# A change to a kernel

A Trainium2 kernel in raw Bass. Each change is traced through the code before it is run; then its result is given, and at the end why.

## The inputs

The reference program's inputs, by name, type and shape:

~~~text
L0_attn_x: float32 [8, 512, 128]
L0_attn_w_qkv: float32 [384, 128]
L0_attn_w_out: float32 [128, 128]
L0_ffn_ln1_g: float32 [128]
L0_ffn_ln1_b: float32 [128]
L0_ffn_ln2_g: float32 [128]
L0_ffn_ln2_b: float32 [128]
L0_ffn_w_qkv: float32 [128, 384]
L0_ffn_w_o: float32 [128, 128]
L0_ffn_w_gate: float32 [128, 8]
L0_ffn_w1: float32 [8, 128, 512]
L0_ffn_b1: float32 [8, 512]
L0_ffn_w2: float32 [8, 512, 128]
L0_ffn_b2: float32 [8, 128]
~~~

## The kernel

This version passes the check below. Parts that the changes do not touch are left out, as marked.

~~~python
from contextlib import ExitStack
import numpy as np
import concourse.bass as bass
from concourse import mybir
F32 = mybir.dt.float32
BF16 = mybir.dt.bfloat16
U32 = mybir.dt.uint32
I32 = mybir.dt.int32
ALU = mybir.AluOpType
ACT = mybir.ActivationFunctionType
AX_X = mybir.AxisListType.X
P = 128
B, T, C = 8, 512, 128
NT = T // P
H, HD = 16, 8
SCALE = float(HD) ** -0.5
EPS = 1e-5
E, F = 8, 512
FT = F // P
TOP = 2
NEG = -3e38
N = B * T
WEIGHT, PLACE = C, C + 1
ROW = C + 2
CHOICES = TOP * NT
BLK = 2 * P
BLT = BLK // P
BLOCKS = TOP * N // BLK + E
SEG = N + BLK
SEG_BLOCKS = N // BLK
SPARE = BLOCKS - TOP * N // BLK
TABLE_ROWS = E * SEG + SPARE * BLK
DEPTH = 8
W_DEPTH = 4
PACK_W1, PACK_W2, PACK_B1, PACK_B2 = 0, F, F + FT * C, F + FT * C + FT
PACK = PACK_B2 + C
LOCAL, CAUSAL = 0, 1
UNITS = 2 * B
GROUP = 4
GROUPS = H // GROUP
VW = 16
QUAD = 32
PARTS = 3
Q_SLOTS = (slice(0, 3), slice(3, 6, 2), slice(4, 5))
K_SLOTS = (slice(2, 5), slice(0, 6, 5), slice(1, 2))
SLOTS = 7
STACK_ROWS = SLOTS * HD
SHIFT_ROWS = tuple(d * SLOTS + SLOTS - 1 for d in range(2))
CHUNKS = {
# ... lines 50 to 52 left out
STEPS = {layer: GROUPS * len(CHUNKS[layer]) for layer in CHUNKS}
RING = 2 * GROUP
def max_banks(layer):
    out = []
    for g in range(GROUPS):
        for i in range(NT):
            first = max(0, i - 1) * P if layer == LOCAL else 0
            keys = (i + 1) * P - first
            heads = T // keys
            out += [(i, h, heads, first, keys) for h in range(g * GROUP, (g + 1) * GROUP, heads)]
    return out
BANKS = {layer: max_banks(layer) for layer in (LOCAL, CAUSAL)}
JOBS = {
    LOCAL: {0: ("v",), 1: ("xt",), 2: ("qk",), 3: ("t0", "t1"), 4: ("t2", "t3"), 5: ("on",), 6: ("shift", "out")},
    CAUSAL: {0: ("v",), 2: ("xt",), 3: ("qk",), 4: ("t0", "t1"), 5: ("t2", "t3"), 6: ("on",), 7: ("out",), 9: ("xf", "shift"),
             10: ("route",), 11: ("rank",)},
}
MAX_STEPS = {LOCAL: range(0, 6), CAUSAL: range(0, 9)}
SEGMENTS = [(-2, 0), (-1, 0), (0, 0), (1, 0), (2, 2), (6, 0), (7, 0), (8, 0), (9, 0), (10, 2), (14, 0), (15, 0), (16, 0)]
def floor0(n):
    return max(0, n) if isinstance(n, int) else n
class Iteration:
    def __init__(self, pair, rep):
        self.pair, self.parity, self.rep = pair, rep % 2, rep
        self.layer_now = self.layer(0)
        self.steps = STEPS[self.layer_now]
    def exists(self, off):
        return 0 <= self.rep + off < UNITS
    def layer(self, off):
        return LOCAL if self.rep + off < B else CAUSAL
    def unit(self, off):
        return self.pair * 2 + (self.parity + off)
    def batch(self, off):
        return self.unit(off) - (0 if self.layer(off) == LOCAL else B)
    def slot(self, off):
        return (self.parity + off) % 2
    def same_parity_before(self, off):
        return self.pair + (self.parity + off) // 2
    def before(self, off, local, causal):
        if self.layer(off) == LOCAL:
            return self.unit(off) * local
        return self.batch(off) * causal + B * local
    def jobs(self, step):
        return JOBS[self.layer_now].get(step, ())
    def banks_at(self, step):
        if not self.exists(1) or step not in MAX_STEPS[self.layer_now]:
            return range(0)
        n, steps = len(BANKS[self.layer(1)]), MAX_STEPS[self.layer_now]
        k = step - steps[0]
        return range(n * k // len(steps), n * (k + 1) // len(steps))
def build(nc, x, w_qkv1, w_out1, g1, b1, g2, b2, w_qkv2, w_o2, w_gate, w1, bias1, w2, bias2, out):
    ctx = ExitStack()
    with ctx:
        def sb(name, shape, dt=F32):
            return ctx.enter_context(nc.sbuf_tensor(name, shape, dt))
        def sem(name):
            return ctx.enter_context(nc.semaphore(name))
        tokens = sb("tokens", [P, B, NT, C])
        resid = sb("resid", [P, B, NT, C])
        pack = sb("pack", [P, E, PACK])
# ... lines 113 to 122 left out
        parts = [sb(f"parts_{s}", [P, PARTS, T], BF16) for s in "qk"]
        rest = [sb(f"rest_{s}", [P, T]) for s in "qk"]
# ... lines 125 to 133 left out
        o_norm = sb("o_norm", [P, NT, C])
# ... lines 135 to 174 left out
        wq1_raw, wo1_raw, bias1_raw = raw[:, 0:3, :], raw[:, 3, :], rest[1][0:E * FT, 0:C]
        hidden = probs
        def words(stack):
            return stack[:, :, :].rearrange("p h t -> p (h t)").bitcast(F32)
# ... lines 179 to 183 left out
        def bank(name):
            return ctx.enter_context(nc.psum_tensor(name, [P, T], F32))
# ... lines 186 to 188 left out
        misc = [bank(f"misc{i}") for i in range(2)]
        hidden_ps = score_ps + max_ps
        y_ps = o_ps
        scratch = nc.dram_tensor("parts_dram", (2, 2, H, STACK_ROWS, T), BF16, kind="Internal").ap()
        table = nc.dram_tensor("rows_dram", (TABLE_ROWS, ROW), F32, kind="Internal").ap()
        outputs = nc.dram_tensor("outputs_dram", (TOP * N, C), F32, kind="Internal").ap()
        attn_w = sem("attn_w")
        moe_w = sem("moe_w")
        tokens_in = sem("tokens_in")
        consts = sem("consts")
        zeroed = sem("zeroed")
        va_cleared = sem("va_cleared")
        pool_zeroed = sem("pool_zeroed")
# ... lines 202 to 206 left out
        h_ready = sem("h_ready")
        xt_ps, xt_sb = sem("xt_ps"), sem("xt_sb")
        q_ps, k_ps = sem("q_ps"), sem("k_ps")
        part0 = [sem(f"part0_{s}") for s in "qk"]
        rest_ready = [sem(f"rest_{s}_ready") for s in "qk"]
        part1 = [sem(f"part1_{s}") for s in "qk"]
        part2 = [sem(f"part2_{s}") for s in "qk"]
        stored = [sem(f"stored_{s}") for s in "qk"]
# ... lines 215 to 226 left out
        ont_ps, ont_sb = sem("ont_ps"), sem("ont_sb")
        proj_ps, y_ready = sem("proj_ps"), sem("y_ready")
        LN = {}
# ... lines 230 to 232 left out
        sum_ready = sem("sum_ready")
# ... lines 234 to 250 left out
        block_ps, biased, block_done = sem("block_ps"), sem("biased"), sem("block_done")
        y_out = [sem(f"y_out{i}") for i in range(DEPTH)]
        y_in = sem("y_in")
        pair_sum, final_sum = sem("pair_sum"), sem("final_sum")
        result_ready, result_out = sem("result_ready"), sem("result_out")
        ROUTE = ("vals", "idx", "idf", "eq0", "eq1", "sum", "w0")
        PLACING = ("at", "next", "own", "sum", "rows")
        PAIRS = FT // 2
        ATTN_LOADS = 16 * 10
        HALVES = 2
        MOE_LOADS = 16 * (2 + E)
        STEPS_ALL = B * (STEPS[LOCAL] + STEPS[CAUSAL])
        CHUNKS_ALL = GROUP * STEPS_ALL
        BANKS_ALL = B * (len(BANKS[LOCAL]) + len(BANKS[CAUSAL]))
        def chunks_before(it, off):
            return it.before(off, GROUP * STEPS[LOCAL], GROUP * STEPS[CAUSAL])
        def steps_before(it, off):
            return it.before(off, STEPS[LOCAL], STEPS[CAUSAL])
        def banks_before(it, off):
            return it.before(off, len(BANKS[LOCAL]), len(BANKS[CAUSAL]))
        dve_stands, pool_stands, sp_stands = sem("dve_stands"), sem("pool_stands"), sem("sp_stands")
        def run(eng, iteration):
            for first, pairs in SEGMENTS:
                if not pairs:
                    iteration(Iteration(first // 2, first))
                    continue
                with eng.Fori(first // 2, first // 2 + pairs) as pair:
                    iteration(Iteration(pair, first))
                    iteration(Iteration(pair, first + 1))
        def loads(turn, like, off, depth=DEPTH):
            return turn * (DEPTH // depth) + ((like % DEPTH - off) // depth + 1)
        def run_blocks(eng, stage):
            for n in range(DEPTH):
                stage(n, n, 0)
            with eng.Fori(1, BLOCKS // DEPTH) as turn:
                for i in range(DEPTH):
                    stage(turn * DEPTH + i, DEPTH + i, turn)
            for n in range(BLOCKS, BLOCKS + 2):
                stage(n, n, n // DEPTH)
        def run_rows(eng, row):
            row(0, (0, 1))
            with eng.Fori(1, B // HALVES - 1) as b:
                row(b, (0, b + 1))
            with eng.Fori(B // HALVES - 1, B - 1) as b:
                row(b, (1, b + 1))
            row(B - 1, None)
        block = ctx.enter_context(nc.Block())
        @block.sync
        def _(sp):
            def by_slot(p, side):
                return scratch[p, side].rearrange("h (d s) t -> (h d) s t", s=SLOTS)
            def load_tokens(it, off):
                p = it.slot(off)
                sp.wait_ge(xt_ps, floor0(it.unit(off - 1)))
                sp.dma_start(h_in[p][:, :, :], x[it.batch(off)].rearrange("(t p) c -> p t c", p=P)).then_inc(h_loaded[p], 16)
            def store_parts(it, off):
                p = it.slot(off)
                for side, slots in ((0, Q_SLOTS), (1, K_SLOTS)):
                    sp.wait_ge(part2[side], it.unit(off + 1))
                    for g in range(GROUPS):
                        sp.wait_ge(qk_loaded[p][g], floor0(it.same_parity_before(off) * 32))
                    sp.sem_inc(sp_stands, 1)
                    for part in range(PARTS):
                        place = by_slot(p, side)[:, slots[part], :]
                        sp.dma_start(place, parts[side][:, part, :].unsqueeze(1).to_broadcast(place.shape)).then_inc(stored[side], 16)
            def load_group(it, off, g):
                p = it.slot(off)
                for side in range(2):
                    sp.wait_ge(stored[side], it.unit(off + 1) * (16 * PARTS))
                sp.sem_inc(sp_stands, 1)
                if it.exists(off - 2):
                    types = len(CHUNKS[it.layer(off - 2)])
                    sp.wait_ge(scores_ready, chunks_before(it, off - 2) + (g + 1) * types * GROUP)
                    sp.sem_inc(sp_stands, 1)
                heads = slice(g * GROUP, (g + 1) * GROUP)
                for side, stack in ((0, q_st[p]), (1, k_st[p])):
                    sp.dma_start(stack[0:STACK_ROWS, heads, :], scratch[p, side, heads].rearrange("h r t -> r h t")).then_inc(qk_loaded[p][g], 16)
            def write_shift(it, off):
                p = it.slot(off)
                sp.wait_ge(lo_ready, it.unit(off + 1))
                for g in range(GROUPS):
                    sp.wait_ge(qk_loaded[p][g], (it.same_parity_before(off) + 1) * 32)
                for row, shift in zip(SHIFT_ROWS, (shift_hi, shift_lo)):
                    sp.dma_start(q_st[p][row:row + 1, :, :], shift[:, :]).then_inc(shift_in[p], 16)
            def iteration(it):
                if it.exists(2) and it.layer(2) == LOCAL:
                    load_tokens(it, 2)
                if it.exists(0) and it.layer(0) == LOCAL:
                    e = it.unit(0)
                    sp.dma_start(pack[:, e, PACK_W2:PACK_B1].rearrange("p (f c) -> p f c", c=C),
                                 w2[e].rearrange("(f p) c -> p f c", p=P)).then_inc(moe_w, 16)
                    share = table.rearrange("(n p r) c -> n p r c", n=B, p=P)
                    sp.dma_start(share[it.unit(0)], spare_row.unsqueeze(1).to_broadcast([P, TABLE_ROWS // (B * P), ROW])
                                 ).then_inc(spared, 16)
                if it.exists(2):
                    store_parts(it, 2)
                    for g in range(GROUPS - 1):
                        load_group(it, 2, g)
                if it.exists(1):
                    write_shift(it, 1)
                if it.exists(2):
                    load_group(it, 2, GROUPS - 1)
            sp.wait_ge(consts, 1)
            for p in range(2):
                for side, constant in ((0, zeros_b), (1, ones_b)):
                    sp.dma_start(by_slot(p, side)[:, SLOTS - 1, :], constant).then_inc(shift_rows, 16)
            sp.wait_ge(shift_rows, 64)
            sp.wait_ge(zeroed, 2)
            sp.wait_ge(pool_zeroed, 2)
            sp.wait_ge(consts, 4)
            run(sp, iteration)
            sp.wait_ge(setup_sb, 1)
            sp.wait_ge(moe_w, MOE_LOADS)
            sp.wait_ge(scores_ready, CHUNKS_ALL)
            sp.wait_ge(planned, 1)
            sp.wait_ge(rows_out, B * CHOICES * 16)
            def stage(n, like, turn):
                if like >= BLOCKS:
                    return
                i, w = like % DEPTH, like % W_DEPTH
                if like >= DEPTH:
                    sp.wait_ge(y_out[i], turn * (BLT * 16))
                    sp.sem_inc(sp_stands, 1)
                first = nc.values_load(block_row[0:1, bass.ds(n, 1)], engines=[mybir.EngineType.SP], min_val=0,
                                       max_val=TABLE_ROWS - BLK)
                sp.dma_start(block_x[i], table[bass.ds(first, BLK), :].rearrange("(t p) c -> p t c", p=P)).then_inc(x_in[i], 16)
                if like >= W_DEPTH:
                    sp.wait_ge(block_done, n - (W_DEPTH - 1))
                    sp.sem_inc(sp_stands, 1)
                expert = nc.values_load(block_expert[0:1, bass.ds(n, 1)], engines=[mybir.EngineType.SP], min_val=0, max_val=E - 1)
                sp.dma_start(block_w[w], pack[:, bass.ds(expert, 1), :].rearrange("p e w -> p (e w)")).then_inc(w_in[w], 16)
            run_blocks(sp, stage)
            for done in y_out:
# ... lines 384 to 392 left out
        def _(pool):
# ... lines 394 to 415 left out
            nc.gpsimd.memset(tri_b[:, :], 1.0)
            nc.gpsimd.memset(not_after[:, :, :], 1.0).then_inc(consts, 1)
            nc.gpsimd.iota(next_row[:, :], pattern=[[SEG, E]], base=0, channel_multiplier=0, allow_small_or_imprecise_dtypes=True)
            nc.gpsimd.iota(block_from[:, :, :], pattern=[[SEG, E], [BLK, SEG_BLOCKS]], base=0, channel_multiplier=0,
# ... lines 420 to 422 left out
            nc.gpsimd.iota(places[:, :, :, :], pattern=[[T, B], [N, TOP], [P, NT]], base=0, channel_multiplier=1)
            pool.wait_ge(consts, 5)
            nc.gpsimd.affine_select(out=tri_b[:, :], in_=tri_b[:, :], compare_op=ALU.is_ge, fill=0.0, base=-1,
                                    pattern=[[1, P]], channel_multiplier=-1)
            nc.gpsimd.affine_select(out=not_after[:, :, :], in_=not_after[:, :, :], compare_op=ALU.is_ge, fill=0.0, base=0,
                                    pattern=[[1, E], [-1, E]], channel_multiplier=0).then_inc(consts, 1)
            def send(b, j):
                if j == 0:
                    pool.wait_ge(placing, (b + 1) * len(PLACING))
                    pool.wait_ge(rows_copied, b + 1)
                    pool.wait_ge(rows_ready, b + 1)
                    pool.wait_ge(spared, B * 16)
                    pool.sem_inc(pool_stands, 1)
                nc.gpsimd.indirect_dma_start(out=table[:, :], out_offset=bass.IndirectOffsetOnAxis(ap=row_at[:, j:j + 1], axis=0),
                                             in_=rows[:, j // NT, j % NT, :], in_offset=None, bounds_check=TABLE_ROWS - 1,
                                             oob_is_err=False).then_inc(rows_out, 16)
            def root(kind, n):
                pool.wait_ge(LN[kind][2], n + 1)
                _, _, var_eps, rstd = norm_sb[kind]
                nc.gpsimd.tensor_tensor(rstd[:, :], var_eps[:, :], neg_half[:, :], ALU.pow).then_inc(LN[kind][3], 1)
            def iteration(it):
                types = len(CHUNKS[it.layer_now])
                for k in range(it.steps):
                    def roots():
                        if k == (0 if it.layer_now == LOCAL else 1) and it.exists(2) and it.layer(2) == CAUSAL:
                            root("h", it.batch(2))
                        if "out" in it.jobs(k - 1) and it.exists(-1):
                            root("x1" if it.layer(-1) == LOCAL else "moe", it.batch(-1))
                    if not it.exists(0):
                        roots()
                    if it.exists(0):
                        chunk = CHUNKS[it.layer_now][k % types]
                        own = [col for _, _, _, col in chunk]
                        ahead = [col + P for _, _, n, col in chunk if it.layer_now == LOCAL and n > P]
                        for c in range(GROUP):
                            n = k * GROUP + c
                            if c == 2:
                                roots()
                            pool.wait_ge(exp_done, chunks_before(it, 0) + n + 1)
                            pool.sem_inc(pool_stands, 1)
                            for columns, sign in ((own, 1), (ahead, -1)):
                                if not columns:
                                    continue
                                step = columns[-1] - columns[0] or P
                                view = probs[:, n % RING, columns[0]:columns[-1] + P]
                                if len(columns) > 1:
                                    view = probs[:, n % RING, :].rearrange("p (n q) -> p n q", q=P)[
                                        :, columns[0] // P:columns[-1] // P + 1:step // P, :]
                                    pattern = [[0, len(columns)], [sign, P]]
                                else:
                                    pattern = [[sign, P]]
                                last = nc.gpsimd.affine_select(out=view, in_=view, compare_op=ALU.is_ge, fill=0.0, base=0,
                                                               pattern=pattern, channel_multiplier=-sign)
                            last.then_inc(masked, 1)
                    if "qk" in it.jobs(k - 1) and it.exists(2):
                        for side in range(2):
                            pool.wait_ge(part1[side], it.unit(3))
                            nc.gpsimd.tensor_tensor(parts[side][:, 2, :], rest[side][:, :], parts[side][:, 1, :],
                                                    ALU.subtract).then_inc(part2[side], 1)
                    if it.exists(-2) and it.layer(-2) == CAUSAL and k < NT:
                        for r in range(TOP):
                            send(it.batch(-2), k * TOP + r)
# ... lines 485 to 487 left out
            def stage(m, like, turn):
                if like < 2:
                    return
                n, i = m - 2, like % 2
                pool.wait_ge(block_done, n + 1)
                pool.sem_inc(pool_stands, 1)
                for t in range(BLT):
                    place = block_x[(like - 2) % DEPTH][:, t, PLACE:ROW].bitcast(U32)
                    nc.gpsimd.indirect_dma_start(out=outputs[:, :], out_offset=bass.IndirectOffsetOnAxis(ap=place, axis=0),
                                                 in_=block_y[i][:, t, :], in_offset=None, bounds_check=TOP * N - 1,
                                                 oob_is_err=False).then_inc(y_out[(like - 2) % DEPTH], 16)
            run_blocks(pool, stage)
            def both(half, b):
                pool.wait_ge(y_in, (half + 1) * 32)
                nc.gpsimd.tensor_tensor(tokens[:, b, :, :], tokens[:, b, :, :], second[:, b, :, :], ALU.add).then_inc(pair_sum, 1)
            def row(b, then):
                if then:
                    both(*then)
                root("final", b)
            both(0, 0)
            run_rows(pool, row)
        @block.scalar
        def _(act):
            act.dma_start(wq1_raw, w_qkv1.rearrange("(s o) c -> o s c", o=P)).then_inc(attn_w, 16)
            act.dma_start(wo1_raw, w_out1).then_inc(attn_w, 16)
            act.dma_start(bias1_raw, bias1.rearrange("e (f p) -> (e f) p", p=P)).then_inc(attn_w, 16)
            act.dma_start(wq_sb[1][:, :], w_qkv2).then_inc(attn_w, 16)
            act.dma_start(wo_sb[1][:, :], w_o2).then_inc(attn_w, 16)
            act.dma_start(wg_sb[:, :], w_gate).then_inc(attn_w, 16)
            for i, v in enumerate((g1, b1, g2, b2)):
                act.dma_start(norms[:, i:i + 1], v.unsqueeze(1)).then_inc(attn_w, 16)
            act.dma_start(tokens[:, :, :, :].rearrange("p b t c -> p (b t) c"),
                          x.rearrange("b (t p) c -> p (b t) c", p=P)).then_inc(tokens_in, 16)
            act.wait_ge(setup_ps, 2)
            nc.scalar.activation(wq_sb[0][:, :], misc[0][:, 0:3 * C], ACT.Copy)
            nc.scalar.activation(wo_sb[0][:, :], misc[1][:, 0:C], ACT.Copy)
            nc.scalar.activation(pack[:, :, PACK_B1:PACK_B2], misc[1][:, C:C + E * FT].rearrange("p (e f) -> p e f", f=FT),
                                 ACT.Copy).then_inc(setup_sb, 1)
            act.dma_start(pack[:, :, PACK_W1:PACK_W2], w1.rearrange("e d f -> d e f")).then_inc(moe_w, 16)
            act.dma_start(pack[:, :, PACK_B2:PACK], bias2.unsqueeze(0).to_broadcast([P, E, C])).then_inc(moe_w, 16)
            def copy_o(it, off, g):
                types = len(CHUNKS[it.layer(off)])
                act.wait_ge(pv_done, steps_before(it, off) + (g + 1) * types)
                act.wait_ge(ot_ps, floor0(it.unit(off - 1) * NT))
                nc.scalar.activation(o_t[it.slot(off)][:, g, :], o_ps[g % 2][:, :], ACT.Copy).then_inc(o_copied, 1)
            def take(it, k):
# ... lines 534 to 538 left out
                if "on" in it.jobs(k) and it.exists(-1):
                    act.wait_ge(ont_ps, it.unit(0))
                    act.wait_ge(proj_ps, floor0(it.unit(-1)))
                    if it.exists(-2) and it.layer(-2) == CAUSAL:
                        act.wait_ge(logits_ps, it.batch(-1))
                    nc.scalar.activation(o_norm_t[:, :], misc[0][:, :], ACT.Copy).then_inc(ont_sb, 1)
                if "xt" in it.jobs(k) and it.exists(2):
# ... lines 546 to 561 left out
                if it.exists(-1) and it.layer(-1) == CAUSAL:
                    if "xf" in it.jobs(k):
                        act.wait_ge(xf_ps, it.batch(0))
                        act.wait_ge(proj_ps, it.unit(0))
                        nc.scalar.activation(moe_in_t[:, :], misc[1][:, :], ACT.Identity, scale=norms[:, 2:3],
# ... lines 567 to 573 left out
            def iteration(it):
                types = len(CHUNKS[it.layer_now])
                for k in range(it.steps):
                    if not it.exists(0):
                        take(it, k)
                    if it.exists(0):
                        width = sum(n for _, _, n, _ in CHUNKS[it.layer_now][k % types])
                        for c in range(GROUP):
                            n = k * GROUP + c
                            if c == 2:
                                take(it, k)
                            act.wait_ge(scores_ready, chunks_before(it, 0) + n + 1)
                            act.wait_ge(pv_done, floor0(steps_before(it, 0) + (k - 1)))
                            nc.scalar.activation(probs[:, n % RING, 0:width], score_ps[n % 2][:, 0:width], ACT.Exp,
                                                 scale=SCALE).then_inc(exp_done, 1)
# ... lines 589 to 591 left out
            def stage(m, like, turn):
                if 1 <= like <= BLOCKS:
                    n, i, w = m - 1, (like - 1) % 2, (like - 1) % W_DEPTH
                    if like >= 3:
                        act.wait_ge(block_ps, n - 1)
                    for f in range(FT):
                        if f % 2 == 0:
                            act.wait_ge(hidden_filled, n * PAIRS + (f // 2 + 1))
                        nc.scalar.activation(hidden[:, i * FT + f, 0:BLK], hidden_ps[2 * i + f // 2][:, f % 2 * BLK:(f % 2 + 1) * BLK],
                                             ACT.Gelu_apprx_tanh, bias=block_w[w][:, PACK_B1 + f:PACK_B1 + f + 1]).then_inc(hidden_ready, 1)
                if like < BLOCKS:
                    act.wait_ge(bx_ps, m + 1)
                    if like >= 2:
                        act.wait_ge(hidden_filled, (m - 1) * PAIRS)
                    nc.scalar.activation(block_xt[like % 2], misc[like % 2][:, 0:BLK], ACT.Identity, scale=norms[:, 2:3],
                                         bias=norms[:, 3:4]).then_inc(bx_sb, 1)
            run_blocks(act, stage)
            def row(b, then):
                act.wait_ge(result_ready, b + 1)
                act.dma_start(out[b].rearrange("(t p) c -> p t c", p=P), tokens[:, b, :, :]).then_inc(result_out, 16)
            run_rows(act, row)
        @block.vector
        def _(dve):
# ... lines 615 to 621 left out
            def norm_stats(kind, n, source, ready):
                stats_done, mean_done, var_done, _ = LN[kind]
                stats, mean_var, var_eps, _ = norm_sb[kind]
                dve.wait_ge(ready, n)
                for t in range(NT):
                    last = nc.vector.bn_stats(stats[:, t, :], source[:, t, :])
                last.then_inc(stats_done, 1)
                dve.wait_ge(stats_done, n + 1)
                dve.sem_inc(dve_stands, 1)
                for t in range(NT):
                    last = nc.vector.bn_aggr(mean_var[:, t, :], stats[:, t, :])
                last.then_inc(mean_done, 1)
                dve.wait_ge(mean_done, n + 1)
                nc.vector.tensor_scalar(var_eps[:, :], mean_var[:, :, 1], EPS, None, ALU.add).then_inc(var_done, 1)
            def norm_apply(kind, n, source, target, ready):
                _, mean_var, _, rstd = norm_sb[kind]
                dve.wait_ge(LN[kind][3], n + 1)
                for t in range(NT):
                    last = nc.vector.tensor_scalar(target[:, t, :], source[:, t, :], mean_var[:, t, 0:1], rstd[:, t:t + 1],
                                                   ALU.subtract, ALU.mult)
                last.then_inc(ready, 1)
            def divide(it, t):
# ... lines 644 to 646 left out
                dve.wait_ge(ot_ps, n + 1)
                nc.vector.reciprocal(inv_sum[:, :].unsqueeze(2), o_view[:, :, HD:HD + 1]).then_inc(inv_ready, 1)
                dve.wait_ge(inv_ready, n + 1)
                dve.wait_ge(ont_ps, floor0(it.unit(-1)))
                if it.exists(-2):
                    if it.layer(-2) == LOCAL:
                        dve.wait_ge(x1_ready, it.batch(-1) if it.layer(-1) == LOCAL else B)
                    else:
                        dve.wait_ge(moe_in_ready, it.batch(-1))
                nc.vector.tensor_tensor(o_norm[:, t, :].rearrange("p (h d) -> p h d", d=HD), o_view[:, :, 0:HD],
                                        inv_sum[:, :].unsqueeze(2).to_broadcast([P, H, HD]), ALU.mult).then_inc(on_ready, 1)
            def finish(it):
                dve.wait_ge(proj_ps, it.unit(0))
                b = it.batch(-1)
                proj = misc[1][:, :].rearrange("p (t c) -> p t c", c=C)
                if it.layer(-1) == LOCAL:
                    dve.wait_ge(tokens_in, 16)
                    dve.wait_ge(x1_ready, b)
                    nc.vector.tensor_tensor(y[:, :, :], proj, tokens[:, b, :, :], ALU.add).then_inc(y_ready, 1)
                    dve.wait_ge(y_ready, it.unit(0))
                    norm_stats("x1", b, y, x1_ready)
                else:
                    dve.wait_ge(x1_ready, B)
                    dve.wait_ge(moe_in_ready, b)
                    dve.wait_ge(sum_ready, b)
                    nc.vector.tensor_tensor(y[:, :, :], proj, resid[:, b, :, :], ALU.add).then_inc(y_ready, 1)
                    dve.wait_ge(y_ready, it.unit(0))
                    dve.wait_ge(h_ready, b + 1)
                    nc.vector.tensor_tensor(resid[:, b, :, :], y[:, :, :], resid[:, b, :, :], ALU.add).then_inc(sum_ready, 1)
                    norm_stats("moe", b, y, moe_in_ready)
            def finish_norm(it):
                b = it.batch(-1)
                if it.layer(-1) == LOCAL:
                    norm_apply("x1", b, y, resid[:, b, :, :], x1_ready)
                else:
                    dve.wait_ge(xf_ps, floor0(b))
                    dve.wait_ge(rows_out, floor0(b * (CHOICES * 16)))
                    dve.wait_ge(spared, B * 16)
                    norm_apply("moe", b, y, rows[:, 0, :, 0:C], moe_in_ready)
            def route(it):
                b = it.batch(-1)
                done = {name: b * len(ROUTE) + (i + 1) for i, name in enumerate(ROUTE)}
                dve.wait_ge(routed, b * len(ROUTE))
                dve.wait_ge(logits_ps, b + 1)
                nc.vector.tensor_copy(logits[:, :, :].rearrange("p t e -> p (t e)"), misc[1][:, 0:NT * E]).then_inc(logits_sb, 1)
# ... lines 692 to 705 left out
                dve.wait_ge(ranked, b)
                dve.wait_ge(placing, b * len(PLACING))
                for r in range(TOP):
                    nc.vector.tensor_tensor(chosen[:, r * NT:(r + 1) * NT, :], expert_ids[:, :, :],
                                            top_idf[:, :, r:r + 1].to_broadcast([P, NT, E]), ALU.is_equal).then_inc(routed, 1)
            def place(it):
                b = it.batch(-1)
# ... lines 713 to 726 left out
            def weigh(it):
                b = it.batch(-1)
                done = {name: b * len(ROUTE) + (i + 1) for i, name in enumerate(ROUTE)}
                weight = [rows[:, r, :, WEIGHT:WEIGHT + 1].rearrange("p t c -> p (t c)") for r in range(TOP)]
                dve.wait_ge(gap_exped, b + 1)
                nc.vector.tensor_scalar(gap_sum[:, :], gap_exp[:, :], 1.0, None, ALU.add).then_inc(routed, 1)
                dve.wait_ge(routed, done["sum"])
                nc.vector.reciprocal(weight[0], gap_sum[:, :]).then_inc(routed, 1)
                for r in range(TOP):
                    nc.vector.tensor_copy(rows[:, r, :, PLACE:ROW].bitcast(U32).rearrange("p t c -> p (t c)"), places[:, b, r, :])
                dve.wait_ge(routed, done["w0"])
                nc.vector.tensor_tensor(weight[1], gap_exp[:, :], weight[0], ALU.mult).then_inc(rows_ready, 1)
            def norm_input(it, k):
                if it.exists(2) and it.layer(2) == CAUSAL:
                    b = it.batch(2)
                    if k == 0:
                        dve.wait_ge(x1_ready, b + 1)
                        norm_stats("h", b, resid[:, b, :, :], h_ready)
                    if k == 1:
                        dve.wait_ge(xt_ps, it.unit(1))
                        norm_apply("h", b, resid[:, b, :, :], h_in[it.slot(2)], h_ready)
# ... lines 748 to 784 left out
            def iteration(it):
                for k in range(it.steps):
                    if it.layer_now == LOCAL:
                        norm_input(it, k)
                    for n in it.banks_at(k):
                        i, h, heads, _, keys = BANKS[it.layer(1)][n]
                        p = it.slot(1)
                        dve.wait_ge(max_filled, banks_before(it, 1) + (n + 1))
                        dve.wait_ge(maxt_ps, floor0(it.unit(0)))
                        nc.vector.tensor_reduce(row_max[p][:, i, h:h + heads],
                                                max_ps[n % 2][:, :][:, 0:heads * keys].rearrange("p (h k) -> p h k", k=keys),
                                                AX_X, ALU.max).then_inc(max_taken, 1)
                    if it.layer_now == CAUSAL:
                        norm_input(it, k)
                    take(it, k)
            run(dve, iteration)
            def plan():
                PLAN = ("used", "blocks", "end_terms", "end", "skip", "past", "expert", "limited", "past_rows", "rows", "first")
                done = {name: i + 1 for i, name in enumerate(PLAN)}
                blocks = [P, BLOCKS, E]
                dve.wait_ge(placing, B * len(PLACING))
                for side in range(2):
                    dve.wait_ge(part2[side], UNITS)
                nc.vector.tensor_tensor(block_used, next_row[:, :].unsqueeze(2).to_broadcast([P, E, SEG_BLOCKS]),
                                        block_from[:, :, :], ALU.is_gt).then_inc(planning, 1)
                dve.wait_ge(planning, done["used"])
                nc.vector.tensor_reduce(blocks_of[:, :], block_used, AX_X, ALU.add).then_inc(planning, 1)
                dve.wait_ge(planning, done["blocks"])
                nc.vector.tensor_tensor(end_terms, blocks_of[:, :].unsqueeze(1).to_broadcast([P, E, E]), not_after[:, :, :],
                                        ALU.mult).then_inc(planning, 1)
                dve.wait_ge(planning, done["end_terms"])
                nc.vector.tensor_reduce(end_block[:, :], end_terms, AX_X, ALU.add).then_inc(planning, 1)
                nc.vector.tensor_scalar(skip_rows[:, :], blocks_of[:, :], -float(BLK), float(SEG), ALU.mult, ALU.add).then_inc(planning, 1)
                dve.wait_ge(planning, done["skip"])
                nc.vector.tensor_tensor(past, block_no[:, :].unsqueeze(2).to_broadcast(blocks),
                                        end_block[:, :].unsqueeze(1).to_broadcast(blocks), ALU.is_ge).then_inc(planning, 1)
                dve.wait_ge(planning, done["past"])
                nc.vector.tensor_reduce(block_f[:, 0, :], past, AX_X, ALU.add).then_inc(planning, 1)
                dve.wait_ge(planning, done["expert"])
                nc.vector.tensor_scalar(block_expert, block_f[:, 0, :], float(E - 1), None, ALU.min).then_inc(planning, 1)
                nc.vector.tensor_tensor(past, past, skip_rows[:, :].unsqueeze(1).to_broadcast(blocks),
                                        ALU.mult).then_inc(planning, 1)
                dve.wait_ge(planning, done["past_rows"])
                nc.vector.tensor_reduce(block_f[:, 1, :], past, AX_X, ALU.add).then_inc(planning, 1)
                dve.wait_ge(planning, done["rows"])
                nc.vector.scalar_tensor_tensor(out=block_row, in0=block_no[:, :], scalar=float(BLK), in1=block_f[:, 1, :],
                                               op0=ALU.mult, op1=ALU.add).then_inc(planned, 1)
            plan()
            dve.wait_ge(ont_ps, UNITS)
            def stage(m, like, turn):
                if like < 2:
                    return
                n, i, d, w = m - 2, like % 2, (like - 2) % DEPTH, (like - 2) % W_DEPTH
                dve.wait_ge(block_ps, n + 1)
                if like >= 4:
                    dve.wait_ge(y_out[(like - 4) % DEPTH], loads(turn, like, 4) * (BLT * 16))
                nc.vector.tensor_tensor(block_y[i], y_ps[i][:, 0:BLK].rearrange("p (t c) -> p t c", c=C),
                                        block_w[w][:, PACK_B2:PACK].unsqueeze(1).to_broadcast([P, BLT, C]), ALU.add).then_inc(biased, 1)
                dve.wait_ge(biased, n + 1)
                for t in range(BLT):
                    last = nc.vector.tensor_scalar(block_y[i][:, t, :], block_y[i][:, t, :], block_x[d][:, t, WEIGHT:WEIGHT + 1], None,
                                                   ALU.mult)
                last.then_inc(block_done, 1)
            run_blocks(dve, stage)
            def add(b):
                dve.wait_ge(pair_sum, b + 1)
                nc.vector.tensor_tensor(resid[:, b, :, :], resid[:, b, :, :], tokens[:, b, :, :], ALU.add).then_inc(final_sum, 1)
            def row(b, then):
                dve.wait_ge(final_sum, b + 1)
                norm_stats("final", b, resid[:, b, :, :], result_ready)
                if then:
                    add(then[1])
                norm_apply("final", b, resid[:, b, :, :], tokens[:, b, :, :], result_ready)
            dve.wait_ge(sum_ready, B)
            add(0)
            run_rows(dve, row)
        @block.tensor
        def _(pe):
            pe.wait_ge(consts, 3)
            pe.wait_ge(attn_w, ATTN_LOADS)
            for s in range(3):
                last = nc.tensor.transpose(misc[0][:, s * C:(s + 1) * C], wq1_raw[:, s, :], ident[:, :])
            last.then_inc(setup_ps, 1)
            nc.tensor.transpose(misc[1][:, 0:C], wo1_raw, ident[:, :])
            nc.tensor.transpose(misc[1][:, C:C + E * FT], bias1_raw, ident[0:E * FT, 0:E * FT]).then_inc(setup_ps, 1)
            pe.wait_ge(zeroed, 2)
            for o in o_ps:
                last = nc.tensor.matmul(o[:, :], q_st[0][:, 0, 0:P], q_st[0][:, 0, :], start=True, stop=True)
            last.then_inc(o_cleared, 1)
            pe.wait_ge(setup_sb, 1)
            def score_chunk(it, k, c):
                n = k * GROUP + c
                types = len(CHUNKS[it.layer_now])
                h = (k // types) * GROUP + c
                p = it.slot(0)
                if n == 0:
                    pe.wait_ge(shift_in[p], (it.same_parity_before(0) + 1) * 32)
                pe.wait_ge(exp_done, floor0(chunks_before(it, 0) + (n - 1)))
                for j, q0, width, col in CHUNKS[it.layer_now][k % types]:
                    last = nc.tensor.matmul(score_ps[n % 2][:, col:col + width], k_st[p][:, h, j * P:(j + 1) * P],
                                            q_st[p][:, h, q0:q0 + width], start=True, stop=True)
                last.then_inc(scores_ready, 1)
# ... lines 887 to 902 left out
            def max_bank(it, n):
                layer = it.layer(1)
                i, h0, heads, first, keys = BANKS[layer][n]
                p = it.slot(1)
                if i == 0 and first == 0 and h0 % GROUP == 0:
                    pe.wait_ge(qk_loaded[p][h0 // GROUP], (it.same_parity_before(1) + 1) * 32)
                pe.wait_ge(max_taken, floor0(banks_before(it, 1) + (n - 1)))
                for m in range(heads):
                    nc.tensor.matmul(max_ps[n % 2][:, m * keys:(m + 1) * keys], q_st[p][:, h0 + m, i * P:(i + 1) * P],
                                     k_st[p][:, h0 + m, first:first + keys], start=True, stop=False)
                    tiles = 2 if layer == LOCAL and i > 0 else 1
                    last = nc.tensor.matmul(max_ps[n % 2][:, (m + 1) * keys - tiles * P:(m + 1) * keys], ident_b[:, :],
                                            mask_b[:, 2 - tiles:2, :].rearrange("p n k -> p (n k)"), start=False, stop=True)
                last.then_inc(max_filled, 1)
            def side_jobs(it, k):
# ... lines 918 to 979 left out
                if it.exists(-1) and it.layer(-1) == CAUSAL:
                    if "xf" in jobs:
                        pe.wait_ge(moe_in_ready, it.batch(0))
                        for t in range(NT):
                            last = nc.tensor.transpose(misc[1][:, t * P:(t + 1) * P], rows[:, 0, t, 0:C], ident[:, :])
                        last.then_inc(xf_ps, 1)
                    if "route" in jobs:
                        pe.wait_ge(xf_sb, it.batch(0))
                        for t in range(NT):
                            last = nc.tensor.matmul(misc[1][:, t * E:(t + 1) * E], moe_in_t[:, t * P:(t + 1) * P], wg_sb[:, :],
                                                    start=True, stop=True)
                        last.then_inc(logits_ps, 1)
                    if "rank" in jobs:
                        pe.wait_ge(routed, it.batch(-1) * len(ROUTE) + 5)
                        width = CHOICES + 1
                        for d in range(width):
# ... lines 996 to 1007 left out
                    last.then_inc(maxt_ps, 1)
            def iteration(it):
                for k in range(it.steps):
                    banks = it.banks_at(k)
                    each = -(-len(banks) * 2 // 5)
                    first = (0, each, 2 * each, len(banks), len(banks))
                    def maxima(part):
                        for n in banks[min(len(banks), first[part]):min(len(banks), first[part + 1])]:
                            max_bank(it, n)
                    for c in range(GROUP):
                        if it.exists(0):
                            score_chunk(it, k, c)
                        if c == 0:
                            side_jobs(it, k)
                        maxima(c)
                        if c == 2:
                            if k == 0 and it.exists(-1):
                                times_v(it, -1, STEPS[it.layer(-1)] - 1)
                            elif k > 0 and it.exists(0):
                                times_v(it, 0, k - 1)
            run(pe, iteration)
            pe.wait_ge(exp_done, CHUNKS_ALL)
            pe.wait_ge(max_taken, BANKS_ALL)
            pe.wait_ge(o_copied, UNITS * GROUPS)
            pe.wait_ge(ont_sb, UNITS)
            pe.wait_ge(placing, B * len(PLACING))
            def stage(m, like, turn):
                if 1 <= like <= BLOCKS:
                    n, i, w = m - 1, (like - 1) % 2, (like - 1) % W_DEPTH
                    pe.wait_ge(w_in[w], loads(turn, like, 1, W_DEPTH) * 16)
                    pe.wait_ge(bx_sb, n + 1)
                    if like >= 3:
                        pe.wait_ge(hidden_ready, (n - 1) * FT)
                    for f in range(FT):
                        last = nc.tensor.matmul(hidden_ps[2 * i + f // 2][:, f % 2 * BLK:(f % 2 + 1) * BLK],
                                                block_w[w][:, PACK_W1 + f * P:PACK_W1 + (f + 1) * P], block_xt[i],
                                                start=True, stop=True)
                        if f % 2 == 1:
                            last.then_inc(hidden_filled, 1)
                if like < BLOCKS:
                    pe.wait_ge(x_in[like % DEPTH], loads(turn, like, 0) * 16)
                    if like >= 2:
                        pe.wait_ge(bx_sb, m - 1)
                    for t in range(BLT):
                        last = nc.tensor.transpose(misc[like % 2][:, t * P:(t + 1) * P], block_x[like % DEPTH][:, t, 0:C], ident[:, :])
                    last.then_inc(bx_ps, 1)
                if like >= 2:
                    n, i, w = m - 2, like % 2, (like - 2) % W_DEPTH
                    pe.wait_ge(hidden_ready, (n + 1) * FT)
                    if like >= 4:
                        pe.wait_ge(biased, n - 1)
                    for t in range(BLT):
                        for f in range(FT):
                            last = nc.tensor.matmul(y_ps[i][:, t * C:(t + 1) * C], hidden[:, i * FT + f, t * P:(t + 1) * P],
                                                    block_w[w][:, PACK_W2 + f * C:PACK_W2 + (f + 1) * C],
                                                    start=(f == 0), stop=(f == FT - 1))
                    last.then_inc(block_ps, 1)
            run_blocks(pe, stage)
INPUTS = ["L0_attn_x", "L0_attn_w_qkv", "L0_attn_w_out", "L0_ffn_ln1_g", "L0_ffn_ln1_b", "L0_ffn_ln2_g", "L0_ffn_ln2_b",
          "L0_ffn_w_qkv", "L0_ffn_w_o", "L0_ffn_w_gate", "L0_ffn_w1", "L0_ffn_b1", "L0_ffn_w2", "L0_ffn_b2"]
def kernel(**inputs):
# ... lines 1069 to 1072 left out
    for name in INPUTS:
        a = np.ascontiguousarray(inputs[name])
        arrays[f"in_{name}"] = a
        args.append(nc.dram_tensor(f"in_{name}", a.shape, mybir.dt.from_np(a.dtype), kind="ExternalInput").ap())
    args.append(nc.dram_tensor("out_x", (B, T, C), F32, kind="ExternalOutput").ap())
# ... lines 1078 to 1081 left out
~~~

## The check

Each version is built for the chip and then run in the instruction-level simulator with its race detector on. The run must end, and the outputs must be finite and agree with the reference within bounds. A version can fail by a data race, a semaphore race, a deadlock, NaN or inf, wrong values, a read of memory that it has not written, or a refusal by the build. The simulator fills memory that was never written with NaN and refuses most reads of bytes that still belong to an earlier tile. The race detector takes semaphore waits and drains, with what follows from them, as order. Queue order serves between TensorE's matmuls and transposes, except in the row-tile case below; on another engine it does not order a compute instruction's write after an earlier compute instruction's read, whatever the distance. It also counts as data races, when nothing orders them, two engines on one PSUM bank and 32-partition quadrant, reads included; two matmuls from different row tiles of one tiling mode into one bank and quadrant; and two Pool instructions in which different Q7 cores both read or both write the same 16 partitions, the cores being counted from each operand's start partition. A wait on an engine's compute instruction covers its earlier compute instructions. Most reads of SBUF or PSUM bytes last written under another tensor's name are refused, padding included.

## Change 1, to the kernel above

~~~diff
--- before.py
+++ after.py
@@ -64,10 +64,9 @@
 BANKS = {layer: max_banks(layer) for layer in (LOCAL, CAUSAL)}
 JOBS = {
     LOCAL: {0: ("v",), 1: ("xt",), 2: ("qk",), 3: ("t0", "t1"), 4: ("t2", "t3"), 5: ("on",), 6: ("shift", "out")},
-    CAUSAL: {0: ("v",), 2: ("xt",), 3: ("qk",), 4: ("t0", "t1"), 5: ("t2", "t3"), 6: ("on",), 7: ("out",), 9: ("xf", "shift"),
-             10: ("route",), 11: ("rank",)},
+    CAUSAL: {0: ("v",), 2: ("xt",), 3: ("qk",), 4: ("t0", "t1"), 5: ("t2", "t3"), 6: ("on",), 7: ("out",), 9: ("xf",), 10: ("shift", "route"), 11: ("rank",)},
 }
-MAX_STEPS = {LOCAL: range(0, 6), CAUSAL: range(0, 9)}
+MAX_STEPS = {LOCAL: range(0, 6), CAUSAL: range(0, 10)}
 SEGMENTS = [(-2, 0), (-1, 0), (0, 0), (1, 0), (2, 2), (6, 0), (7, 0), (8, 0), (9, 0), (10, 2), (14, 0), (15, 0), (16, 0)]
 def floor0(n):
     return max(0, n) if isinstance(n, int) else n
@@ -192,6 +191,7 @@
         scratch = nc.dram_tensor("parts_dram", (2, 2, H, STACK_ROWS, T), BF16, kind="Internal").ap()
         table = nc.dram_tensor("rows_dram", (TABLE_ROWS, ROW), F32, kind="Internal").ap()
         outputs = nc.dram_tensor("outputs_dram", (TOP * N, C), F32, kind="Internal").ap()
+        raw_w = sem("raw_w")
         attn_w = sem("attn_w")
         moe_w = sem("moe_w")
         tokens_in = sem("tokens_in")
@@ -256,9 +256,10 @@
         ROUTE = ("vals", "idx", "idf", "eq0", "eq1", "sum", "w0")
         PLACING = ("at", "next", "own", "sum", "rows")
         PAIRS = FT // 2
-        ATTN_LOADS = 16 * 10
+        RAW_LOADS = 16 * 3
+        ATTN_LOADS = 16 * 7
         HALVES = 2
-        MOE_LOADS = 16 * (2 + E)
+        MOE_LOADS = 16 * (1 + 2 * E)
         STEPS_ALL = B * (STEPS[LOCAL] + STEPS[CAUSAL])
         CHUNKS_ALL = GROUP * STEPS_ALL
         BANKS_ALL = B * (len(BANKS[LOCAL]) + len(BANKS[CAUSAL]))
@@ -333,10 +334,15 @@
                 for row, shift in zip(SHIFT_ROWS, (shift_hi, shift_lo)):
                     sp.dma_start(q_st[p][row:row + 1, :, :], shift[:, :]).then_inc(shift_in[p], 16)
             def iteration(it):
-                if it.exists(2) and it.layer(2) == LOCAL:
+                if it.exists(2) and it.layer(2) == LOCAL and it.rep >= 0:
                     load_tokens(it, 2)
+                if it.rep == 0:
+                    sp.dma_start(tokens[:, :, :, :].rearrange("p b t c -> p (b t) c"),
+                                 x.rearrange("b (t p) c -> p (b t) c", p=P)).then_inc(tokens_in, 16)
+                    sp.dma_start(pack[:, :, PACK_B2:PACK], bias2.unsqueeze(0).to_broadcast([P, E, C])).then_inc(moe_w, 16)
                 if it.exists(0) and it.layer(0) == LOCAL:
                     e = it.unit(0)
+                    sp.dma_start(pack[:, e, PACK_W1:PACK_W2], w1[e]).then_inc(moe_w, 16)
                     sp.dma_start(pack[:, e, PACK_W2:PACK_B1].rearrange("p (f c) -> p f c", c=C),
                                  w2[e].rearrange("(f p) c -> p f c", p=P)).then_inc(moe_w, 16)
                     share = table.rearrange("(n p r) c -> n p r c", n=B, p=P)
@@ -350,6 +356,8 @@
                     write_shift(it, 1)
                 if it.exists(2):
                     load_group(it, 2, GROUPS - 1)
+            for first in range(2):
+                load_tokens(Iteration(first // 2 - 1, first - 2), 2)
             sp.wait_ge(consts, 1)
             for p in range(2):
                 for side, constant in ((0, zeros_b), (1, ones_b)):
@@ -448,6 +456,11 @@
                             root("h", it.batch(2))
                         if "out" in it.jobs(k - 1) and it.exists(-1):
                             root("x1" if it.layer(-1) == LOCAL else "moe", it.batch(-1))
+                            if it.layer(-1) == CAUSAL:
+                                b = it.batch(-1)
+                                pool.wait_ge(h_ready, b + 1)
+                                pool.sem_inc(pool_stands, 1)
+                                nc.gpsimd.tensor_tensor(resid[:, b, :, :], y[:, :, :], resid[:, b, :, :], ALU.add).then_inc(sum_ready, 1)
                     if not it.exists(0):
                         roots()
                     if it.exists(0):
@@ -508,23 +521,19 @@
             run_rows(pool, row)
         @block.scalar
         def _(act):
-            act.dma_start(wq1_raw, w_qkv1.rearrange("(s o) c -> o s c", o=P)).then_inc(attn_w, 16)
-            act.dma_start(wo1_raw, w_out1).then_inc(attn_w, 16)
-            act.dma_start(bias1_raw, bias1.rearrange("e (f p) -> (e f) p", p=P)).then_inc(attn_w, 16)
+            act.dma_start(wq1_raw, w_qkv1.rearrange("(s o) c -> o s c", o=P)).then_inc(raw_w, 16)
+            act.dma_start(wo1_raw, w_out1).then_inc(raw_w, 16)
+            act.dma_start(bias1_raw, bias1.rearrange("e (f p) -> (e f) p", p=P)).then_inc(raw_w, 16)
             act.dma_start(wq_sb[1][:, :], w_qkv2).then_inc(attn_w, 16)
             act.dma_start(wo_sb[1][:, :], w_o2).then_inc(attn_w, 16)
             act.dma_start(wg_sb[:, :], w_gate).then_inc(attn_w, 16)
             for i, v in enumerate((g1, b1, g2, b2)):
                 act.dma_start(norms[:, i:i + 1], v.unsqueeze(1)).then_inc(attn_w, 16)
-            act.dma_start(tokens[:, :, :, :].rearrange("p b t c -> p (b t) c"),
-                          x.rearrange("b (t p) c -> p (b t) c", p=P)).then_inc(tokens_in, 16)
             act.wait_ge(setup_ps, 2)
             nc.scalar.activation(wq_sb[0][:, :], misc[0][:, 0:3 * C], ACT.Copy)
             nc.scalar.activation(wo_sb[0][:, :], misc[1][:, 0:C], ACT.Copy)
             nc.scalar.activation(pack[:, :, PACK_B1:PACK_B2], misc[1][:, C:C + E * FT].rearrange("p (e f) -> p e f", f=FT),
                                  ACT.Copy).then_inc(setup_sb, 1)
-            act.dma_start(pack[:, :, PACK_W1:PACK_W2], w1.rearrange("e d f -> d e f")).then_inc(moe_w, 16)
-            act.dma_start(pack[:, :, PACK_B2:PACK], bias2.unsqueeze(0).to_broadcast([P, E, C])).then_inc(moe_w, 16)
             def copy_o(it, off, g):
                 types = len(CHUNKS[it.layer(off)])
                 act.wait_ge(pv_done, steps_before(it, off) + (g + 1) * types)
@@ -653,6 +662,7 @@
                         dve.wait_ge(x1_ready, it.batch(-1) if it.layer(-1) == LOCAL else B)
                     else:
                         dve.wait_ge(moe_in_ready, it.batch(-1))
+                        dve.wait_ge(sum_ready, it.batch(-1))
                 nc.vector.tensor_tensor(o_norm[:, t, :].rearrange("p (h d) -> p h d", d=HD), o_view[:, :, 0:HD],
                                         inv_sum[:, :].unsqueeze(2).to_broadcast([P, H, HD]), ALU.mult).then_inc(on_ready, 1)
             def finish(it):
@@ -671,8 +681,6 @@
                     dve.wait_ge(sum_ready, b)
                     nc.vector.tensor_tensor(y[:, :, :], proj, resid[:, b, :, :], ALU.add).then_inc(y_ready, 1)
                     dve.wait_ge(y_ready, it.unit(0))
-                    dve.wait_ge(h_ready, b + 1)
-                    nc.vector.tensor_tensor(resid[:, b, :, :], y[:, :, :], resid[:, b, :, :], ALU.add).then_inc(sum_ready, 1)
                     norm_stats("moe", b, y, moe_in_ready)
             def finish_norm(it):
                 b = it.batch(-1)
@@ -830,7 +838,7 @@
                 nc.vector.scalar_tensor_tensor(out=block_row, in0=block_no[:, :], scalar=float(BLK), in1=block_f[:, 1, :],
                                                op0=ALU.mult, op1=ALU.add).then_inc(planned, 1)
             plan()
-            dve.wait_ge(ont_ps, UNITS)
+            dve.wait_ge(sum_ready, B)
             def stage(m, like, turn):
                 if like < 2:
                     return
@@ -855,13 +863,12 @@
                 if then:
                     add(then[1])
                 norm_apply("final", b, resid[:, b, :, :], tokens[:, b, :, :], result_ready)
-            dve.wait_ge(sum_ready, B)
             add(0)
             run_rows(dve, row)
         @block.tensor
         def _(pe):
             pe.wait_ge(consts, 3)
-            pe.wait_ge(attn_w, ATTN_LOADS)
+            pe.wait_ge(raw_w, RAW_LOADS)
             for s in range(3):
                 last = nc.tensor.transpose(misc[0][:, s * C:(s + 1) * C], wq1_raw[:, s, :], ident[:, :])
             last.then_inc(setup_ps, 1)
@@ -872,6 +879,7 @@
                 last = nc.tensor.matmul(o[:, :], q_st[0][:, 0, 0:P], q_st[0][:, 0, :], start=True, stop=True)
             last.then_inc(o_cleared, 1)
             pe.wait_ge(setup_sb, 1)
+            pe.wait_ge(attn_w, ATTN_LOADS)
             def score_chunk(it, k, c):
                 n = k * GROUP + c
                 types = len(CHUNKS[it.layer_now])
@@ -1011,6 +1019,8 @@
                     banks = it.banks_at(k)
                     each = -(-len(banks) * 2 // 5)
                     first = (0, each, 2 * each, len(banks), len(banks))
+                    if it.layer_now == CAUSAL:
+                        first = [(len(banks) * part + 3) // 4 for part in range(5)]
                     def maxima(part):
                         for n in banks[min(len(banks), first[part]):min(len(banks), first[part + 1])]:
                             max_bank(it, n)
~~~

### Trace

1. The diff, in order.
- JOBS/MAX_STEPS: the causal "shift" moves from step 9 to 10; causal maxima spread over steps 0-9.
- New semaphore `raw_w`; RAW_LOADS 48, ATTN_LOADS 112, MOE_LOADS 16*(1+2E).
- SP: `load_tokens` for reps -2 and -1 goes ahead of the constants; `tokens` and bias2 load at rep 0; W1 loads per expert.
- Pool: takes over `resid += y` and increments `sum_ready`.
- ACT: the first three loads go to `raw_w`; the loads of tokens, W1 and bias2 leave.
- DVE: new `sum_ready` wait in `divide`; the add and its `h_ready` wait leave `finish`; `ont_ps` wait replaced by `sum_ready` B.
- PE: waits `raw_w`, then `attn_w` after `setup_sb`; causal maxima in four parts.

2. Counts. `raw_w`: wq1, wo1, bias1, 3*16 = 48. `attn_w`: wq_sb[1], wo_sb[1], wg_sb and four norms, 7*16 = 112. `moe_w`: one bias2, 8 of W1 and 8 of W2, 17*16 = 272 = 16*(1+16). PE (`raw_w`, `attn_w`) and SP (`moe_w`) wait only for full totals, so a partial count cannot pass; the Trainium skill's DMA page says only the full count means that the data has landed.

3. Are norms or wg_sb read before they land, now that `setup_ps` no longer implies them? The ACT setup copies read only misc. Later ACT uses of norms that are printed (`xf`, block stage) follow PE semaphores `xf_ps` and `bx_ps`, and PE passes `pe.wait_ge(attn_w, ATTN_LOADS)` before any of its main work. That line closes the printed ones. The "xt" copy is partly left out; its printed counterpart `xt_ps` comes from PE after the same wait.

4. Early token loads. `Iteration(-1, -2)`: parity 0, `unit(2)` = -2+0+2 = 0, slot 0, wait `xt_ps` floor0(-1) = 0. `Iteration(-1, -1)`: parity 1, unit 1, slot 1, wait 0. These are the same pairs and reps as SEGMENTS gives; the body now skips negative reps, so each batch loads once. Rep 0 loads batch 2 after `xt_ps` >= 1. Could `h_in` share bytes with something used in setup? Its allocation is left out. Overlap of slot 0 with `raw` would already have lacked an order before the change, because ahead of that load SP waited for nothing that follows `setup_ps`. Overlap with `zeros_b` or `ones_b` would have been ordered by `shift_rows` 64 and now would not; no printed line suggests it, so it stays a small unseen risk.

5. Tokens, bias2, W1. Rep 0 is the static segment (0, 0), so each runs once. The first printed reader of tokens is `finish` for unit 0 in rep 1, behind `dve.wait_ge(tokens_in, 16)`. SP reaches rep 0 after `lo_ready` 1 and the rep -1 stores, none of which needs rep 1, so no cycle. W1: `pack[:, e, 0:512]` is [128, 512] and `w1[e]` is [128, 512]; e runs 0..7 over the local units. Readers wait for 272. ACT's pack write covers only the B1 columns, disjoint from these loads. Legal operands.

6. Pool add, batch b. `root("moe", b)` waits var_done b+1. DVE issues that increment after waiting for `y_ready`, so y is written and DVE's read of `resid[b]` for y is complete. `pool.wait_ge(h_ready, b + 1)` puts the write after `norm_apply("h", b)` has read `resid[b]`. Both operands are SBUF fp32 [128, 4, 128], legal on GpSimd, all starting at partition 0. Its neighbours on Pool, the rstd power and the mask selects, touch other bytes.

7. Who overwrites y while Pool still reads? The next `finish` keeps `dve.wait_ge(sum_ready, b)`: for b = 1 it needs one add. If y shares bytes with `o_norm`, `divide` now waits `sum_ready >= batch(-1)`: at rep 10, batch(-1) = 1, requiring the add for batch 0, issued in rep 9 step 8. For rep 9, layer(-2) is LOCAL and no add is outstanding. `norm_stats` and `norm_apply` on DVE only read y. Closed.

8. The removed waits. Last add: rep 16, step 8, where `roots()` runs without chunks, giving `sum_ready` 8 = B. That rests on DVE having waited `proj_ps` 16; PE's projection follows its `ont_ps` transposes, and a wait on PE covers earlier PE instructions. So `sum_ready` B implies `ont_ps` 16, plus Pool's read of y. `add(0)` is still after it.

9. Maxima. Causal has 1+2+4+4 = 11 banks per group, 44 in all. Steps 0..9: 44k//10 gives 0, 4, 8, ..., 39, 44, four or five each. n = 4: boundaries 0,1,2,3,4; n = 5: (3, 8, 13, 18, 23)//4 = 0,2,3,4,5; n = 0: all 0. The slices cover each bank once, and in increasing order, as `max_taken` needs. BANKS_ALL is unaffected.

10. Deadlock from maxima at c = 3 or step 9? In step k DVE reduces all its banks, then runs `take`. PE's c = 3 score needs exp of c = 1, which ACT issues before its `take(k)`. `times_v(k-1)` follows masks of step k-1. So PE reaches `maxima(3)` without DVE's take(k). Step 9 is the new place: PE's `xf` waits `moe_in_ready` before step 9's banks. If `finish_norm` sat in DVE's take(9), DVE would wait for those banks first and a cycle would form. Pool's root is at step 8 (`"out" in it.jobs(k - 1)`). Local has "out" at 6, and local chunk widths suggest eight steps, which puts the apply at 7, hence 8 in causal. The call itself is in left-out lines; the printed pattern points to step 8, with no cycle.

11. Shift at step 10. Step-9 banks precede it on PE and DVE, so row_max is complete. With twelve causal steps, a follower at k+1 still runs at 11. Next rep's first score waits `shift_in`, from `lo_ready`, which needs nothing later. In `side_jobs` the `maxt_ps` block is printed after "rank"; route uses misc[1]. Does the bank of the transposed maxima meet "rank" at step 11 sooner than its reader finishes? Local pairs shift with "out", whose result is misc[1], and the causal base paired it with "xf", also misc[1], so misc[0] is likely for shift. Rank's destination, and DVE's order in take(10), are left out; the verdict cannot rest there.

12. Weighing. The riskiest new access is Pool's read-modify-write of `resid[b]` with y; `pool.wait_ge(h_ready, b + 1)`, var_done and the `sum_ready` waits in `divide` and `finish` close it. The residual risks are the unseen shift/rank bank order, the place of `finish_norm`, and `h_in` sharing. No printed line leads to a failure, so a pass is the forecast, with a data race the likeliest alternative.

Verdict before the run: it passes the check (chance of passing: 77 in 100).

### Result

The version passed the check.

## Why change 1 passed

A near version failed with a data race:

~~~text
RaceCondition: Single-core race (core 0)
WRITE(o_norm) without proper synchronization with prior op READ(o_norm) which is Pool instruction #1046, but this WRITE is only synchronized with Pool instructions through #1045.
Prior Instruction I-3851 :  PL TensorTensor out=[dt.float32@resid_set+3584:[[4096, 128], [1, 512]]] in=[dt.float32@o_norm_set:[[512, 128], [1, 512]], dt.float32@resid_set+3584:[[4096, 128], [1, 512]]] op=AluOpType.add  update:S[sum_ready]++1
[cut]
~~~

From that version to this one:

~~~diff
--- before.py
+++ after.py
@@ -663,4 +663,5 @@
                     else:
                         dve.wait_ge(moe_in_ready, it.batch(-1))
+                        dve.wait_ge(sum_ready, it.batch(-1))
                 nc.vector.tensor_tensor(o_norm[:, t, :].rearrange("p (h d) -> p h d", d=HD), o_view[:, :, 0:HD],
                                         inv_sum[:, :].unsqueeze(2).to_broadcast([P, H, HD]), ALU.mult).then_inc(on_ready, 1)
@@ -838,5 +839,5 @@
                                                op0=ALU.mult, op1=ALU.add).then_inc(planned, 1)
             plan()
-            dve.wait_ge(ont_ps, UNITS)
+            dve.wait_ge(sum_ready, B)
             def stage(m, like, turn):
                 if like < 2:
@@ -863,5 +864,4 @@
                     add(then[1])
                 norm_apply("final", b, resid[:, b, :, :], tokens[:, b, :, :], result_ready)
-            dve.wait_ge(sum_ready, B)
             add(0)
             run_rows(dve, row)
~~~

The most breakable place is the last batch. Pool's add reads `y`, and the message names those bytes `o_norm_set`. The failed pair is that read for batch 7 (`resid_set+3584` = 7*512 elements) against a later `WRITE(o_norm)`. The writer is not named; likely it is the first `block_y` write in DVE's block stage, whose allocation is not printed.

For earlier batches, `divide` likely follows the add indirectly: at rep r it needs results that use masks of rep r-1's later steps, and Pool issues those after the add. At rep 16 no unit is current, so no mask follows the last add. The near version's `dve.wait_ge(ont_ps, UNITS)` covers TensorE's reads, but not the read by this last add. The order reached only #1045, likely the root just before the add, whose result `norm_apply` awaits. The wait on `sum_ready` B stood after `run_blocks`, too late.

Now `dve.wait_ge(sum_ready, B)` stands before the block stage. B is 8, and the eighth increment is that add's. Before the change DVE did the add itself and read `y` there, so Pool never read it.

The rule, from the message and the check: a write needs a wait that covers the earlier read on another engine; a wait covering #1045 does not cover #1046.

On a chip. No chip run of this version is shown, and a pass in the simulator leaves that open.

The trace in hindsight. Step 8 decided it: "`sum_ready` B implies `ont_ps` 16, plus Pool's read of y". Step 12's list of what closes the add is short: the `sum_ready` waits in `divide` and `finish` do not cover the last add, and only the wait before the block stage does. The result settles step 7's condition "If y shares bytes with `o_norm`": they do share. It also settles, for the simulator only, the doubts about `h_in` sharing (step 4), the place of `finish_norm` (step 10) and the shift and rank bank (step 11). Those three rested on left-out lines, as did the twelve and eight steps per unit in steps 10 and 11.

To carry over. When an operation moves to another engine, recheck every later write over its inputs, aliases included, and above all the last trip, where following work on that engine may not carry the order in time and, as here, only the moved operation's own semaphore covers its read.
